# A change to a kernel

A Trainium2 kernel in raw Bass. Each change is traced through the code before it is run; then its result is given, and at the end why.

## The inputs

From the reference program:

~~~python
kernel_name = 'mk_gnn_resnorm_d2_gnn_r8_9c3471'
~~~

The reference program's inputs, by name, type and shape:

~~~text
x: float32 [6250, 256]
src: int32 [100000]
dst: int32 [100000]
edge_attr_64: float32 [100000, 64]
L0_gnn_eps: float32 []
L0_gnn_ee_w1: float32 [64, 256]
L0_gnn_ee_b1: float32 [256]
L0_gnn_ee_w2: float32 [256, 256]
L0_gnn_ee_b2: float32 [256]
L0_gnn_w1: float32 [256, 1024]
L0_gnn_b1: float32 [1024]
L0_gnn_g1: float32 [1024]
L0_gnn_be1: float32 [1024]
L0_gnn_w2: float32 [1024, 1024]
L0_gnn_b2: float32 [1024]
L0_gnn_g2: float32 [1024]
L0_gnn_be2: float32 [1024]
L0_gnn_w3: float32 [1024, 256]
L0_gnn_b3: float32 [256]
L0_gnn_bn_g: float32 [256]
L0_gnn_bn_b: float32 [256]
L1_gnn_W: float32 [256, 256]
L1_gnn_att: float32 [4, 128]
~~~

## The kernel

This version passes the check below. Parts that the changes do not touch are left out, as marked.

~~~python
from contextlib import ExitStack
import concourse.bass as bass
from concourse import mybir
ALU = mybir.AluOpType
ACT = mybir.ActivationFunctionType
AX = mybir.AxisListType
F32 = mybir.dt.float32
I32 = mybir.dt.int32
BF16 = mybir.dt.bfloat16
F32R = mybir.dt.float32r
P = 128
N_NODES, N_EDGES = 6250, 100000
D, EDIM, EMB, H = 256, 64, 256, 1024
HEADS, C = 4, 64
NODE_TILES = -(-N_NODES // P)
EDGE_TILES = -(-N_EDGES // P)
BATCH = 7
UNIT = 2
AHEAD = 4
GROUP = 6
PAD_TILES = 2 * AHEAD * GROUP
ALL_TILES = EDGE_TILES + PAD_TILES
B_HIGH, B_LOW = 64, 96
TILE_ROWS = -(-EDGE_TILES // P)
GROW = C + 1
# ... lines 26 to 31 stand in the diff
LN_EPS = 1e-5
SLOPE = 0.2
DEN_EPS = 1e-16
MANY = 1 << 20
COUNT_ROW = {UNIT: 1, GROUP: 3}
class Chain:
    def __init__(self, eng, sem):
        self.eng, self.sem, self.base, self.count = eng, sem, None, 0
    def note(self, ins):
        self.count += 1
        ins.then_inc(self.sem, 1)
        return self.count
    def reach(self, count):
        self.eng.wait_ge(self.sem, count if self.base is None else self.base + count)
    def step(self, ins):
        self.reach(self.note(ins))
    def enter(self):
        self.reg = self.eng.alloc_register(f"{self.sem.name}_count")
        self.eng.reg_mov(self.reg, self.count)
        self.before = self.count
    def begin(self):
        self.base, self.count = self.eng.snap(self.reg, min_val=0, max_val=MANY * 64), 0
    def end(self):
        self.eng.reg_add(self.reg, self.reg, self.count)
    def leave(self, trips):
        self.count, self.base = self.before + trips * self.count, None
class Walk:
    def __init__(self, eng, plan, name, size=UNIT):
        self.eng, self.plan, self.size = eng, plan, size
        self.row = COUNT_ROW[size]
        self.tile = eng.alloc_register(f"{name}_tile")
        self.node = eng.alloc_register(f"{name}_node")
        self.left = eng.alloc_register(f"{name}_left")
        eng.reg_mov(self.node, 0)
        eng.reg_load(self.tile, plan[0:1, 0, 0:1])
        eng.reg_load(self.left, plan[0:1, self.row, 0:1])
    def place(self):
        return (self.eng.snap(self.tile, min_val=0, max_val=ALL_TILES - self.size),
                self.eng.snap(self.node, min_val=0, max_val=NODE_TILES))
    def advance(self):
        eng = self.eng
        eng.reg_add(self.tile, self.tile, self.size)
        eng.reg_add(self.left, self.left, -1)
        with eng.If_eq(self.left, 0):
            eng.reg_add(self.node, self.node, 1)
            node = eng.snap(self.node, min_val=0, max_val=NODE_TILES)
# ... lines 78 to 97 stand in the diff
def bass_gnn_resnorm(nc, x, srcT, dstT, dst_rows, eaT, eps, ee_w1, ee_b1, ee_w2, ee_b2, w1, b1, g1T,
                     be1T, w2, b2, g2T, be2T, w3, b3, bn_g, bn_b, gat_wT, att_src, att_dst, out):
    with ExitStack() as ctx:
        def sb(name, shape, dt=F32):
            return ctx.enter_context(nc.sbuf_tensor(name, shape, dt))
        in_phase = []
        def phase_sem(name):
            in_phase.append(nc.alloc_semaphore(name))
            return in_phase[-1]
        def end_phase():
            nc.clear_and_free_semaphores(in_phase)
            nc.all_engine_barrier()
            in_phase.clear()
        table = nc.dram_tensor("wh_table", (NODE_TILES * P, TABLE), F32, kind="Internal").ap()
        x1_dram = nc.dram_tensor("x1_rows", (NODE_TILES * P, D), F32, kind="Internal").ap()
        plan = sb("plan", [1, 5, NODE_TILES + 1], I32)
# ... lines 114 to 141 left out
        SUM1 = HEADS * GROW
        sum1 = sums[:, 0:(NODE_TILES + 1) * SUM1].rearrange("p (b f) -> p b f", f=SUM1)
        SPARE = (NODE_TILES + 1) * SUM1
        ARENA = 7000
        def phase_arena(own, columns=ARENA):
            arenas.append(f"arena{len(arenas)}")
            return own.enter_context(nc.sbuf_tensor(arenas[-1], [P, columns], F32))
# ... lines 149 to 164 left out
        with ExitStack() as own:
# ... lines 166 to 185 left out
            ACT_ZEROS = sums.shape[1] - (sums.shape[1] - POOL_ZEROS) // 2 // P * P
            block = own.enter_context(nc.Block())
            @block.scalar
            def _(act):
                act.wait_ge(iota_made, 1)
                to = sums[:, ACT_ZEROS:].rearrange("p (n e) -> p n e", e=P)
                nc.scalar.activation(to, iota_row[:, :].rearrange("p (o e) -> p o e", o=1).to_broadcast(
                    [P, to.shape[1], P]), ACT.Copy, scale=0.0)
            def every_partition(row, n):
                return row.rearrange("(o n) -> o n", o=1).to_broadcast([P, n])
            @block.sync
            def _(sp):
# ... lines 198 to 202 left out
                for row in (B_HIGH, B_LOW):
                    sp.dma_start(ee_b1_raw[row:row + 1, :], ee_b1.rearrange("(o n) -> o n", o=1)).then_inc(loaded, 16)
# ... lines 205 to 207 left out
                for to, of in [(ee_w2s, ee_w2), (w1s, w1), (w2s, w2), (w3s, w3), (gat_w, gat_wT)]:
                    sp.dma_start(to[:, :, :], of.rearrange("(k p) n -> p k n", p=P)).then_inc(weights_in, 16)
                for to, of in [(g1s, g1T), (be1s, be1T), (g2s, g2T), (be2s, be2T)]:
                    sp.dma_start(to[:, :], of).then_inc(weights_in, 16)
                for to, of in [(b1_all, b1), (b2_all, b2), (ee_b2_all, ee_b2), (b3_all, b3),
                               (bn_g_all, bn_g), (bn_b_all, bn_b), (att_s, att_src), (att_d, att_dst)]:
                    sp.dma_start(to[:, :], every_partition(of, to.shape[1])).then_inc(weights_in, 16)
            @block.gpsimd
            def _(pool):
# ... lines 217 to 235 left out
                g.partition_all_reduce(ranges_all, ranges, P, bass.bass_isa.ReduceOp.max).then_inc(reduced, 1)
            @block.vector
            def _(dve):
# ... lines 239 to 245 left out
                chain.step(v.tensor_scalar(dst_neg, dst_f, 0.0, 1.0e6, ALU.is_lt, ALU.mult))
                chain.step(v.tensor_tensor(dst_neg, dst_neg, dst_f, ALU.add))
# ... lines 248 to 250 left out
                v.tensor_scalar(tile_back, tile_no, -1.0, FAR, ALU.mult, ALU.add)
                chain.step(v.tensor_scalar(tile_no, tile_no, 1.0, None, ALU.add))
                for c in range(TILE_ROWS):
                    chain.step(v.tensor_scalar(above, base_hi, lo[:, c:c + 1], None, ALU.is_ge))
                    chain.step(v.scalar_tensor_tensor(meets, base_lo, hi[:, c:c + 1], above, ALU.is_le, ALU.mult))
                    v.scalar_tensor_tensor(ranges[:, 0, :], meets, tile_back[:, c:c + 1], ranges[:, 0, :],
                                           ALU.mult, ALU.max)
                    chain.step(v.scalar_tensor_tensor(ranges[:, 1, :], meets, tile_no[:, c:c + 1],
                                                      ranges[:, 1, :], ALU.mult, ALU.max))
# ... lines 260 to 262 left out
                chain.step(v.tensor_scalar(firsts[0:1, :], r[:, 0, :], -1.0, FAR, ALU.mult, ALU.add))
                v.tensor_scalar(plan[0:1, 0, 0:NODE_TILES], firsts[0:1, :], float(EDGE_TILES), None, ALU.min)
                chain.step(v.scalar_tensor_tensor(counts[0:1, :], r[:, 0, :], -FAR, r[:, 1, :], ALU.add, ALU.add))
                v.memset(plan[0:1, 0, NODE_TILES:], EDGE_TILES)
                for size, times, shift in ((UNIT, 1.0, 1), (GROUP, DIV_GROUP, 16)):
                    row = COUNT_ROW[size]
                    chain.step(v.tensor_scalar(wanted[0:1, :], counts[0:1, :], 1.0, float(size - 1), ALU.max,
                                               ALU.add))
                    chain.step(v.tensor_scalar(counts_i[0:1, 0:NODE_TILES], wanted[0:1, :], times, None, ALU.mult))
                    chain.step(v.tensor_scalar(plan[0:1, row, 0:NODE_TILES], counts_i[0:1, 0:NODE_TILES], shift,
                                               None, ALU.logical_shift_right))
                    v.memset(plan[0:1, row, NODE_TILES:], MANY)
                    chain.step(v.tensor_reduce(total[0:1, :], plan[0:1, row, 0:NODE_TILES], AX.X, ALU.add))
                    chain.step(v.tensor_scalar(counts_i[0:1, 0:1], total[0:1, :], float(AHEAD - 1), None, ALU.add))
                    chain.step(v.tensor_scalar(plan[0:1, row + 1, 0:1], counts_i[0:1, 0:1], 2, None,
                                               ALU.logical_shift_right))
                v.memset(sums[:, 0:POOL_ZEROS], 0.0)
        with ExitStack() as own:
# ... lines 281 to 283 left out
            def _(dve):
# ... lines 285 to 288 left out
                v.tensor_tensor(ee_whl[EDIM:, :], ee_w1_raw[EDIM:, :], ee_whl[EDIM:, :].bitcast(F32), ALU.subtract)
# ... lines 290 to 292 left out
                v.tensor_tensor(ee_whb[low, :], ee_b1_raw[low, :], ee_whb[low, :].bitcast(F32), ALU.subtract)
                v.tensor_scalar(self_row[:, 0:EMB], self_row[:, 0:EMB], 0.0, None, ALU.max)
                v.memset(self_row[:, EMB:], 1.0)
                v.tensor_scalar(eps2[:, :], eps2[:, :], 2.0, None, ALU.add)
                v.tensor_copy(ident_bf[:, :], ident[:, :])
        first.close()
        with ExitStack() as own:
            arena, at = phase_arena(own, ARENA - 2 * 2 * UNIT * P), [0]
            xg = take(arena, at, [AHEAD * UNIT, D])
            hid = take(arena, at, [2, UNIT, (EMB + 2)])
            ea = take(arena, at, [AHEAD, UNIT * P])
            ea_high, ea_low = [own.enter_context(nc.sbuf_tensor(name, [P, 2, UNIT * P], F32R))
                               for name in ("ea_high", "ea_low")]
            hits = take(arena, at, [AHEAD, UNIT, P])
            rel = take(arena, at, [2, UNIT])
            idx = [own.enter_context(nc.sbuf_tensor(f"idx{u}", [P, UNIT], I32)) for u in range(AHEAD)]
            ps_hid = [own.enter_context(nc.psum_tensor(f"ps_hid{i}", [P, UNIT, EMB], F32)) for i in range(2)]
            ps_sum = [own.enter_context(nc.psum_tensor(f"ps_sum{i}", [P, 2, 512], F32)) for i in range(2)]
            def many(name, n=AHEAD):
                return [phase_sem(f"{name}{i}") for i in range(n)]
            ea_in, xg_in = [many("ea_in"), many("ea_in_again")], many("xg_in", AHEAD * UNIT)
            high_set, low_set = many("high_set"), many("low_set")
            rel_set, hits_set = many("rel_set"), many("hits_set")
            hid_mm, hid_set, sum_mm, sum_out = many("hid_mm"), many("hid_set"), many("sum_mm"), many("sum_out")
            ones_set = phase_sem("ones_set")
            idx_set = many("idx_set")
            block = own.enter_context(nc.Block())
            @block.sync
            def _(sp):
                rounds, walk = Rounds(sp, plan, "ea"), Walk(sp, plan, "ea")
                def load(p):
                    tile, _ = walk.place()
                    rounds.seen(low_set, p - AHEAD)
                    for q in range(2):
                        sp.dma_start(ea[q * EDIM:(q + 1) * EDIM, p % AHEAD, :],
                                     eaT[:, bass.ds(tile * P, UNIT * P)]).then_inc(ea_in[q][p % AHEAD], 16)
# ... lines 329 to 338 left out
            def _(pool):
                g = nc.gpsimd
                for s in idx_set:
                    pool.sem_inc(s, 1)
                rounds, walk = Rounds(pool, plan, "xg"), Walk(pool, plan, "xg")
                def index(p):
                    tile, _ = walk.place()
                    rounds.seen(sum_mm, p - AHEAD)
                    g.tensor_copy(idx[p % AHEAD][:, :], src_cols[:, bass.ds(tile, UNIT)]).then_inc(
                        idx_set[p % AHEAD], 1)
                def gather(p):
                    rounds.seen(idx_set, p)
                    walk.advance()
                    for k in range(UNIT):
                        g.indirect_dma_start(xg[:, UNIT * (p % AHEAD) + k, :], None, x,
                                             bass.IndirectOffsetOnAxis(ap=idx[p % AHEAD][:, k:k + 1], axis=0)
                                             ).then_inc(xg_in[UNIT * (p % AHEAD) + k], 16)
# ... lines 356 to 365 left out
                for k in range(UNIT):
                    pool.wait_ge(xg_in[k], pool.snap(rounds.trips * 16) + 16)
            @block.scalar
            def _(act):
                for s in hid_set + high_set:
                    act.sem_inc(s, 1)
                rounds = Rounds(act, plan, "hid")
# ... lines 373 to 394 left out
            def _(pe):
                for s in hid_mm + sum_mm:
                    pe.sem_inc(s, 1)
                rounds = Rounds(pe, plan, "mm")
                def hidden(p):
# ... lines 400 to 402 left out
                    for k in range(UNIT):
# ... lines 404 to 406 left out
                        mm = nc.tensor.matmul(ps_hid[p % 2][:, k, :], ea_low[:, p % 2, tile], ee_whb[:, :],
                                              start=False, stop=True)
                    mm.then_inc(hid_mm[p % AHEAD], 1)
                pe.wait_ge(ones_set, 1)
                hidden(0)
                with pe.Fori(0, rounds.trips):
                    rounds.begin()
                    for u in range(AHEAD):
# ... lines 415 to 418 left out
                        for k in range(UNIT):
# ... lines 420 to 422 left out
                            mm = nc.tensor.matmul(ps_sum[u % 2][:, 1, 0:EMB + 2], hits[:, u, k, :],
                                                  hid[:, u % 2, k, :], start=(k == 0), stop=(k == UNIT - 1))
                        mm.then_inc(sum_mm[u], 1)
                    rounds.end()
            @block.vector
            def _(dve):
                v = nc.vector
                for s in hits_set + sum_out + low_set + rel_set:
                    dve.sem_inc(s, 1)
# ... lines 432 to 435 left out
                before = dve.alloc_register("node_before")
                def low(p):
                    rounds.seen(high_set, p)
                    rounds.seen(hid_mm, p - 2)
                    v.tensor_tensor(ea_low[0:EDIM, p % 2, :], ea[0:EDIM, p % AHEAD, :],
                                    ea_high[0:EDIM, p % 2, :].bitcast(F32), ALU.subtract).then_inc(
                                        low_set[p % AHEAD], 1)
                def compare(p):
                    rounds.seen(hits_set, p - 2)
                    tile, node = walk.place()
                    v.tensor_tensor(rel[:, p % 2, :], dst_cols[:, bass.ds(tile, UNIT)],
                                    node_base[:, bass.ds(node, 1)].to_broadcast([P, UNIT]),
                                    ALU.subtract).then_inc(rel_set[p % AHEAD], 1)
# ... lines 449 to 452 left out
                    for k in range(UNIT):
                        ins = v.tensor_scalar(hits[:, p % AHEAD, k, :], iota_row[:, :], rel[:, p % 2, k:k + 1],
                                              None, ALU.is_equal)
                    ins.then_inc(hits_set[p % AHEAD], 1)
# ... lines 457 to 462 left out
                with dve.Fori(0, rounds.trips):
                    rounds.begin()
                    for u in range(AHEAD):
                        node = compare(u + 1)
# ... lines 467 to 469 left out
                        to = sum0[:, bass.ds(node, 1), :].rearrange("p a f -> p (a f)")
# ... lines 471 to 473 left out
                        v.tensor_tensor(to[:, D + EMB:], to[:, D + EMB:], ps_sum[u % 2][:, 1, EMB:EMB + 1],
                                        ALU.add).then_inc(sum_out[u], 1)
# ... lines 476 to 492 left out
def node_mlp(nc, env):
    e, phase_sem = env, env["phase_sem"]
    take, sum0 = e["take"], e["sum0"]
    KH, KD = H // P, D // P
    STEPS = 5
    with ExitStack() as own:
        def sem(name):
            return phase_sem(name)
        def ps(name, shape):
            return own.enter_context(nc.psum_tensor(name, shape, F32))
        arena, at = e["phase_arena"](own), [0]
# ... lines 504 to 523 left out
        (xa_in, xc_in, edge_set, edge_t, edge_c, e_mm, h_set, h_t, h_c, a1_mm, a1_out, a1_set, a1_n,
         a1_t, a1_c, a2_mm, a2_out, a2_set, a2_n, a2_t, a2_c, y_mm, x1_set, x1_t, x1_c, wh_mm, wh_set,
         x1_stored, wh_stored, xc_used, h0_used, steps, a1_var, a2_var, y_var, y_set, x1_var, x1_fac,
         parts_set, pool_steps) = [sem(f"s_{n}") for n in (
# ... lines 528 to 530 left out
        def pipeline(eng, body, chain=None, last=NODE_TILES):
# ... lines 532 to 535 left out
            with eng.Fori(STEPS - 1, last) as i:
                i = eng.snap(i, min_val=STEPS - 1, max_val=last - 1)
# ... lines 538 to 550 left out
        def rows(dram, i):
            return dram[bass.ds(i * P, P), :]
# ... lines 553 to 577 left out
        def _(pool):
            g, chain = nc.gpsimd, Chain(pool, pool_steps)
            def edges(i):
# ... lines 581 to 583 left out
                g.tensor_tensor(edge_sum, sum0[:, bass.ds(i, 1), D:].rearrange("p a f -> p (a f)"),
                                e["self_row"][:, :], ALU.add).then_inc(edge_set, 1)
# ... lines 586 to 588 left out
            def parts(t):
                no_change = e["powers"][:, 3:4].to_broadcast([P, HEADS])
                pool.wait_ge(wh_set, t + 1)
                chain.step(g.tensor_tensor(wh_parts[:, 0:HEADS], wh_scores, no_change, ALU.add))
                chain.step(g.tensor_tensor(rest, wh_scores, wh_parts[:, 0:HEADS], ALU.subtract))
                chain.step(g.tensor_tensor(wh_parts[:, HEADS:2 * HEADS], rest, no_change, ALU.add))
                g.tensor_tensor(wh_parts[:, 2 * HEADS:], rest, wh_parts[:, HEADS:2 * HEADS],
                                ALU.subtract).then_inc(parts_set, 1)
# ... lines 597 to 612 left out
        def _(pe):
            t_ = nc.tensor
            ident = e["ident"]
            def turn(to, of, n):
                for k in range(n):
                    mm = t_.transpose(to[:, k * P:(k + 1) * P], of[:, k * P:(k + 1) * P], ident[:, :])
                return mm
            def product(to, rowsT, weights, n):
                for k in range(n):
                    mm = t_.matmul(to, rowsT[:, k, :], weights[:, k, :], start=(k == 0), stop=(k == n - 1))
                return mm
# ... lines 624 to 626 left out
            def body(i):
# ... lines 628 to 633 left out
                if runs(i, 1):
# ... lines 635 to 638 left out
                    for n in range(2):
                        mm = product(ps_1[:, n, :], hT, e["w1s"][:, :, half(n)], KD)
                    mm.then_inc(a1_mm, 1)
# ... lines 642 to 681 left out
        def _(act):
            a = nc.scalar
            def scaled(to, scale, shift):
                for k in range(KH):
                    ins = a.activation(to[:, k, :], ps_n[:, k, :], ACT.Relu, bias=shift[:, k:k + 1],
                                       scale=scale[:, k:k + 1])
                return ins
            def copied(to, of):
                return a.activation(to.rearrange("p k n -> p (k n)"), of, ACT.Copy)
# ... lines 691 to 729 left out
        def _(dve):
            v, chain = nc.vector, Chain(dve, steps)
            def wide(t, first, mm, of, bias, a, st, mv, turned, read, aggregated):
                dve.wait_ge(mm, t + 1)
                if not first:
                    dve.wait_ge(turned, t)
                ins = v.tensor_tensor(a.rearrange("p (n f) -> p n f", n=2), of[:, :, :],
                                      bias.rearrange("p (n f) -> p n f", n=2), ALU.add)
                ins.then_inc(read, 1)
                dve.wait_ge(read, t + 1)
                for n in range(2):
                    ins = v.bn_stats(st[:, n, :], a[:, n * 512:(n + 1) * 512])
                chain.step(ins)
# ... lines 743 to 749 left out
            def body(i):
                if runs(i, 3):
                    wide(i - 3, not past(i, 3), a2_mm, ps_2, e["b2_all"][:, :], a2, st2, mv2, a2_t, a2_out, a2_var)
                if runs(i, 4):
                    t = i - 4
                    dve.wait_ge(y_mm, t + 1)
                    chain.step(v.tensor_tensor(y, ps_x[:, 0, :], e["b3_all"][:, :], ALU.add))
                    dve.wait_ge(xc_in, (t + 1) * 16)
                    chain.step(v.tensor_tensor(y, y, xc, ALU.add))
# ... lines 759 to 761 left out
                if runs(i, 4):
                    t = i - 4
                    dve.wait_ge(y_set, t + 1)
                    chain.step(v.tensor_scalar(y, y, mvx[:, 2:3], mvx[:, 3:4], ALU.mult, ALU.add))
                    chain.step(v.tensor_tensor(y, y, e["bn_g_all"][:, :], ALU.mult))
                    chain.step(v.tensor_tensor(y, y, e["bn_b_all"][:, :], ALU.add))
                    v.scalar_tensor_tensor(y, y, 0.0, xc, ALU.max, ALU.add).then_inc(xc_used, 1)
                    dve.wait_ge(xc_used, t + 1)
                    narrow(y, x1_var)
                if runs(i, 0):
# ... lines 772 to 775 left out
                    chain.step(v.scalar_tensor_tensor(h0, xa, e["eps2"][:, 0:1],
                                                      sum0[:, bass.ds(i, 1), 0:D].rearrange("p a f -> p (a f)"),
                                                      ALU.mult, ALU.add))
                    v.scalar_tensor_tensor(h0, e["ee_b2_all"][:, :], edge_sum[:, EMB:EMB + 1], h0,
                                           ALU.mult, ALU.add).then_inc(h0_used, 1)
                if runs(i, 4):
# ... lines 782 to 786 left out
                    v.tensor_scalar(x1, y, mvx[:, 2:3], mvx[:, 3:4], ALU.mult, ALU.add).then_inc(x1_set, 1)
                if runs(i, 0):
                    dve.wait_ge(h0_used, i + 1)
                    dve.wait_ge(e_mm, i + 1)
                    v.tensor_tensor(h0, ps_e[:, 1, :], h0, ALU.add).then_inc(h_set, 1)
                if runs(i, 4):
# ... lines 793 to 796 left out
                    v.tensor_copy(wh[:, :, 0:C], ps_x[:, 0, :].rearrange("p (h c) -> p h c", h=HEADS))
                    chain.step(v.tensor_tensor(prod, ps_x[:, 0, :], e["att_d"][:, :], ALU.mult))
                    chain.step(v.tensor_reduce(e["score_dst"][:, bass.ds(t, 1), :],
                                               prod.rearrange("p (o h c) -> p o h c", o=1, h=HEADS), AX.X, ALU.add))
                    chain.step(v.tensor_tensor(prod, ps_x[:, 0, :], e["att_s"][:, :], ALU.mult))
                    v.tensor_reduce(wh_scores.rearrange("p (h o) -> p h o", o=1),
                                    prod.rearrange("p (h c) -> p h c", h=HEADS), AX.X, ALU.add).then_inc(wh_set, 1)
            pipeline(dve, body, chain)
def attention(nc, env):
    e, phase_sem = env, env["phase_sem"]
    take, sums, sum1, plan = e["take"], e["sums"], e["sum1"], e["plan"]
    src_cols, dst_cols, ident = e["src_cols"], e["dst_cols"], e["ident"]
    with ExitStack() as own:
        def many(name, n=AHEAD):
            return [phase_sem(f"{name}{i}") for i in range(n)]
        def ps(name, shape, dt=F32):
            return own.enter_context(nc.psum_tensor(name, shape, dt))
        at = [e["SPARE"]]
        rows = take(sums, at, [AHEAD * GROUP * TABLE])
        rows_by_slot = rows.rearrange("p (t c) -> p t c", c=TABLE)
        whg = rows_by_slot[:, :, 0:HEADS * GROW].rearrange("p t (h c) -> p t h c", h=HEADS)
        parts = rows.bitcast(BF16).rearrange("p (t c) -> p t c", c=2 * TABLE)[:, :, 2 * HEADS * GROW:]
# ... lines 819 to 821 left out
        arena, at = e["phase_arena"](own), [0]
# ... lines 823 to 826 left out
        flat = take(arena, at, [P]).bitcast(BF16).rearrange("p (g n) -> p g n", n=P)
        partsT = take(arena, at, [P]).bitcast(BF16).rearrange("p (g n) -> p g n", n=P)
        where = take(arena, at, [GROUP, HEADS])
        idle = take(arena, at, [1])
        tile_top = take(arena, at, [GROUP, HEADS])
        top, zt = take(arena, at, [HEADS]), take(arena, at, [HEADS])
        node_z = take(arena, at, [2, 2 * HEADS])
        fall, shrink = take(arena, at, [2, HEADS]), take(arena, at, [2, HEADS])
        ze, zp = take(arena, at, [GROUP, HEADS]), take(arena, at, [2 * GROUP, HEADS])
        idx = [own.enter_context(nc.sbuf_tensor(f"gidx{u}", [P, GROUP], I32)) for u in range(AHEAD)]
        ps_top = [ps(f"ps_top{i}", [P, HEADS, P]) for i in range(BANKS)]
        ps_parts = ps("ps_parts", [P, P], BF16)
        ps_miss = ps("ps_miss", [P, GROUP, P], BF16)
# ... lines 840 to 853 stand in the diff
        def slot(p, n=AHEAD):
            return slice(GROUP * (p % n), GROUP * (p % n) + GROUP)
        @block.gpsimd
        def _(pool):
            g = nc.gpsimd
            for s in rel_set + idx_set:
                pool.sem_inc(s, 1)
            rounds, walk = Rounds(pool, plan, "whg", GROUP), Walk(pool, plan, "whg", GROUP)
            def prepare(p):
                u = p % AHEAD
                rounds.seen(miss_set, p - AHEAD)
                rounds.seen(half_mm, p - AHEAD)
                tile, node = walk.place()
                g.tensor_copy(idx[u][:, :], src_cols[:, bass.ds(tile, GROUP)]).then_inc(idx_set[u], 1)
                g.tensor_tensor(rel[:, u, :], dst_cols[:, bass.ds(tile, GROUP)],
                                e["node_base"][:, bass.ds(node, 1)].to_broadcast([P, GROUP]),
                                ALU.subtract).then_inc(rel_set[u], 1)
                rounds.seen(idx_set, p)
                walk.advance()
                for k in range(GROUP):
                    if k == HALF:
                        rounds.seen(att_mm, p - AHEAD)
                        g.tensor_tensor(idle, e["powers"][:, 0:1], e["powers"][:, 0:1], ALU.add)
                    g.indirect_dma_start(rows_by_slot[:, GROUP * u + k, :], None,
                                         e["table"], bass.IndirectOffsetOnAxis(ap=idx[u][:, k:k + 1], axis=0)
                                         ).then_inc(whg_in[GROUP * u + k], 16)
            for p in range(AHEAD):
                prepare(p)
            with pool.Fori(0, rounds.trips):
                rounds.begin()
                for u in range(AHEAD):
                    prepare(u + AHEAD)
                rounds.end()
            for n in range(AHEAD * GROUP):
                pool.wait_ge(whg_in[n], pool.snap(rounds.trips * 16) + 16)
        @block.scalar
        def _(act):
# ... lines 891 to 897 stand in the diff
                rounds.seen(att_mm, p - AHEAD)
                a.activation(hits[:, slot(p), :], miss[:, slot(p, 2), :], ACT.Copy, bias=1.0,
                             scale=-1.0).then_inc(hits_set[s], 1)
                rounds.seen(turned, p)
                rounds.seen(node_mm, p - 2)
                a.activation(hitsT[:, slot(p, 2), :], ps_miss[:, :, :], ACT.Copy, bias=1.0,
                             scale=-1.0).then_inc(hitsT_set[s], 1)
            def flatten(p):
                for k in range(GROUP):
                    rounds.landed(whg_in, p, k)
                rounds.seen(parts_turned, p - 2)
                a.activation(flat[:, p % 2, 0:PART_ROWS].rearrange("p (k c) -> p k c", k=GROUP),
# ... lines 910 to 916 stand in the diff
                rounds.seen(fall_set, p)
                rounds.seen(att_out, p - 2)
                a.activation(shrink[:, p % 2, :], fall[:, p % 2, :], ACT.Exp).then_inc(shrink_set[p % AHEAD], 1)
            def weights(p):
                rounds.seen(zp_set, p)
                a.activation(whg[:, slot(p), :, C:GROW].rearrange("p k h c -> p k (h c)"),
                             zp[:, slot(p, 2), :], ACT.Exp).then_inc(p_set[p % AHEAD], 1)
            def weigh(p, first, behind):
                if p < 0:
                    return
                if first == 0:
                    rounds.seen(p_set, p)
                for k in range(first, behind):
                    for h in range(HEADS):
                        row = whg[:, GROUP * (p % AHEAD) + k, h, :]
# ... lines 932 to 938 stand in the diff
                    weights(p - 1)
# ... lines 940 to 948 stand in the diff
            turned_parts(0)
            part(0)
            part(1)
            with act.Fori(0, rounds.trips):
                rounds.begin()
                for u in range(AHEAD):
                    part(u + 2)
                rounds.end()
# ... lines 957 to 965 stand in the diff
                rounds.seen(zp_set, p - 1)
                for k in range(GROUP):
                    mm = t.matmul(ps_node[:, k, :], hitsT[:, GROUP * (p % 2) + k, :], node_z[:, p % 2, :],
                                  start=True, stop=True)
                mm.then_inc(node_mm[p % AHEAD], 1)
            def turn_misses(p):
                rounds.seen(miss_set, p)
                rounds.seen(hitsT_set, p - 1)
                for k in range(GROUP):
                    mm = t.transpose(ps_miss[:, k, :], miss[:, GROUP * (p % 2) + k, :], ident_bf[:, :])
                mm.then_inc(turned[p % AHEAD], 1)
            def turn_parts(p):
                rounds.seen(flat_set, p)
                rounds.seen(partsT_set, p - 1)
                t.transpose(ps_parts[0:PART_ROWS, :], flat[:, p % 2, 0:PART_ROWS], ident_bf[:, :]).then_inc(
                    parts_turned[p % AHEAD], 1)
            def spread(p, k):
# ... lines 983 to 999 stand in the diff
                    rounds.seen(att_out, p - 2)
                at = GROUP * (p % AHEAD) + k
                mm = t.matmul(ps_sum[p % 2][:, :, :], hits[:, at, :], whg[:, at, :, :],
                              start=(k == 0), stop=(k == GROUP - 1))
                if k == HALF - 1:
                    mm.then_inc(half_mm[p % AHEAD], 1)
                if k == GROUP - 1:
                    mm.then_inc(att_mm[p % AHEAD], 1)
            def part(p):
                if p >= 1:
                    nodes(p - 1)
                for k in range(GROUP):
                    spread(p, k)
                    if p >= 2 and BANKS - 1 <= k < GROUP - 1:
                        add_up(p - 2, HALF + k - BANKS + 1)
                turn_misses(p + 1)
                turn_parts(p + 1)
                if p >= 1:
                    for k in range(HALF):
                        add_up(p - 1, k)
            turn_misses(0)
            turn_parts(0)
            pe.wait_ge(ones_set, 1)
            part(0)
            part(1)
            with pe.Fori(0, rounds.trips):
                rounds.begin()
                for u in range(AHEAD):
                    part(u + 2)
                rounds.end()
# ... lines 1030 to 1036 stand in the diff
            chain.step(v.tensor_reduce(where, ident[:, 0:PART_ROWS].rearrange(
                "p (k r h) -> p k h r", r=PARTS, h=HEADS), AX.X, ALU.add))
# ... lines 1039 to 1045 stand in the diff
                dve.reg_mov(nodes[n], 0)
            iota_row = e["iota_row"]
            def state(tensor, node):
                return tensor[:, bass.ds(node, 1), :].rearrange("p a h -> p (a h)")
            def misses(p):
# ... lines 1051 to 1057 stand in the diff
                                ALU.not_equal).then_inc(miss_set[p % AHEAD], 1)
# ... lines 1059 to 1067 stand in the diff
                dve.reg_mov(nodes[0], walk.node)
                to_sum = dve.snap(nodes[2], min_val=0, max_val=NODE_TILES)
                walk.advance()
# ... lines 1071 to 1111 stand in the diff
            part(1)
            chain.enter()
            with dve.Fori(0, rounds.trips):
                rounds.begin()
                chain.begin()
                for u in range(AHEAD):
                    part(u + 2)
                chain.end()
                rounds.end()
def output_norm(nc, env):
    e, phase_sem, take, sum1 = env, env["phase_sem"], env["take"], env["sum1"]
    with ExitStack() as own:
        def sem(name):
            return phase_sem(name)
        arena, at = e["phase_arena"](own), [0]
# ... lines 1127 to 1132 left out
        x1_in = [sem("x1_in0"), sem("x1_in1")]
        stored = [sem("stored0"), sem("stored1")]
        low_set, exp_set, var_set, res_set, normed, steps, pool_steps = [
            sem(f"f_{n}") for n in "low exp var res normed steps pool_steps".split()]
# ... lines 1137 to 1140 left out
        def batch(dram, i):
            return dram[bass.ds(i * BATCH * P, BATCH * P), :].rearrange("(t p) d -> p t d", p=P)
        @block.sync
        def _(sp):
# ... lines 1145 to 1151 left out
            with sp.Fori(0, BATCHES // 2 - 1) as j:
                j = sp.snap(j, min_val=0, max_val=BATCHES // 2 - 2)
# ... lines 1154 to 1162 left out
        def halves(eng, body, chain=None):
# ... lines 1164 to 1167 left out
            with eng.Fori(1, BATCHES // 2) as j:
                j = eng.snap(j, min_val=1, max_val=BATCHES // 2 - 1)
# ... lines 1170 to 1186 left out
        def _(act):
            def body(i, q, j):
# ... lines 1189 to 1191 left out
                for n in range(BATCH):
                    ins = nc.scalar.activation(res[:, q, n, :], res[:, q, n, :], ACT.Identity,
                                               bias=mv[:, q, n, 3:4], scale=mv[:, q, n, 2:3])
                ins.then_inc(normed, 1)
            halves(act, body)
        @block.vector
        def _(dve):
            v, chain = nc.vector, Chain(dve, steps)
            def body(i, q, j):
                s = sum1[:, bass.ds(i * BATCH, BATCH), :].rearrange("p a (h c) -> p (a h) c", h=HEADS)
                chain.step(v.tensor_scalar(den, s[:, :, C:GROW].rearrange("p h c -> p (h c)"), DEN_EPS, None,
                                           ALU.add))
                chain.step(v.reciprocal(den, den))
                chain.step(v.tensor_tensor(high.rearrange("p (h c) -> p h c", c=C), s[:, :, 0:C],
                                           den.rearrange("p (h c) -> p h c", c=1).to_broadcast(
                                               [P, BATCH * HEADS, C]), ALU.mult))
# ... lines 1208 to 1211 left out
                row = res[:, q, :, :].rearrange("p t d -> p (t d)")
                chain.step(v.scalar_tensor_tensor(row, high, 0.0, x1[:, q, :, :].rearrange("p t d -> p (t d)"),
                                                  ALU.max, ALU.add))
                dve.wait_ge(exp_set, i + 1)
                chain.step(v.scalar_tensor_tensor(row, low, -1.0, row, ALU.add, ALU.add))
                for n in range(BATCH):
                    ins = v.bn_stats(st[:, n, :], res[:, q, n, :])
                chain.step(ins)
                v.memset(idle, 0.0)
                for n in range(BATCH):
                    ins = v.bn_aggr(mv[:, q, n, 0:2], st[:, n, :])
                ins.then_inc(var_set, 1)
            halves(dve, body, chain)
def kernel(**inputs):
# ... lines 1226 to 1235 left out
    arrays = {
# ... lines 1237 to 1249 left out
        "att_src": a["L1_gnn_att"][:, :C].reshape(-1), "att_dst": a["L1_gnn_att"][:, C:].reshape(-1),
# ... lines 1251 to 1261 left out
~~~

## The check

Each version is built for the chip and then run in the instruction-level simulator with its race detector on. The run must end, and the outputs must be finite and agree with the reference within bounds. A version can fail by a data race, a semaphore race, a deadlock, NaN or inf, wrong values, a read of memory that it has not written, or a refusal by the build. The simulator fills memory that was never written with NaN and refuses most reads of bytes that still belong to an earlier tile.

## Change 1, to the kernel above

~~~diff
--- before.py
+++ after.py
@@ -26,6 +26,7 @@
 PARTS = 3
 TABLE = HEADS * GROW + HEADS * PARTS // 2
 BIG = 2.0 ** 100
+VECTOR_TILES = 1
 BANKS = 3
 DIV_GROUP = float(65536 // GROUP + 1)
 FAR = 1000.0
@@ -78,20 +79,24 @@
             eng.reg_load(self.tile, self.plan[0:1, 0, bass.ds(node, 1)])
             eng.reg_load(self.left, self.plan[0:1, self.row, bass.ds(node, 1)])
 class Rounds:
-    def __init__(self, eng, plan, name, size=UNIT):
-        self.eng, self.name, self.size = eng, name, size
+    def __init__(self, eng, plan, name, size=UNIT, by_tile=False):
+        self.eng, self.name, self.size, self.by_tile = eng, name, size, by_tile
         self.reg = eng.alloc_register(f"{name}_round")
         eng.reg_mov(self.reg, 1)
         self.trips = eng.value_load(plan[0:1, COUNT_ROW[size] + 1, 0:1], min_val=1, max_val=MANY)
-        self.now = [1, 2, 3]
+        self.now, self.tiles = [1, 2, 3], [0, size, 2 * size]
     def begin(self):
         n = self.eng.snap(self.reg, min_val=1, max_val=MANY)
         self.now = [n, self.eng.snap(n + 1), self.eng.snap(n + 2)]
+        if self.by_tile:
+            before = self.eng.snap(n * self.size - self.size, min_val=0, max_val=MANY * self.size)
+            self.tiles = [before] + [self.eng.snap(before + self.size * m) for m in (1, 2)]
     def end(self):
         self.eng.reg_add(self.reg, self.reg, 1)
-    def seen(self, sems, at, k=None):
-        sem = sems[at % AHEAD] if k is None else sems[self.size * (at % AHEAD) + k]
-        self.eng.wait_ge(sem, self.now[1 + at // AHEAD])
+    def seen(self, sems, at):
+        self.eng.wait_ge(sems[at % AHEAD], self.now[1 + at // AHEAD])
+    def seen_tile(self, sems, at, k):
+        self.eng.wait_ge(sems[at % AHEAD], self.tiles[1 + at // AHEAD] + (k + 1))
     def landed(self, sems, at, k=None):
         sem = sems[at % AHEAD] if k is None else sems[self.size * (at % AHEAD) + k]
         self.eng.wait_ge(sem, self.now[at // AHEAD] * 16)
@@ -840,14 +845,15 @@
         ps_node = ps("ps_node", [P, GROUP, 2 * HEADS])
         ps_sum = [ps(f"ps_att{i}", [P, HEADS, GROW]) for i in range(2)]
         whg_in = many("whg_in", AHEAD * GROUP)
-        top_mm, top_read = many("g_topmm", AHEAD * GROUP), many("g_topread", AHEAD * GROUP)
+        top_mm, top_read = many("g_topmm"), many("g_topread")
         (rel_set, idx_set, miss_set, hits_set, turned, parts_turned, flat_set, partsT_set, hitsT_set, node_set,
-         fall_set, shrink_set, node_mm, zp_set, p_set, half_weighed, weighed, half_mm, att_mm, att_out) = [many(n) for n in (
+         fall_set, shrink_set, node_mm, zp_set, p_set, half_weighed, weighed, vector_weighed, half_mm, att_mm, att_out) = [many(n) for n in (
             "g_rel g_idx g_miss g_hits g_turned g_pturned g_flat g_partsT g_hitsT g_node g_fall g_shrink "
-            "g_nodemm g_zp g_p g_hweighed g_weighed g_halfmm g_attmm g_attout").split()]
+            "g_nodemm g_zp g_p g_hweighed g_weighed g_vweighed g_halfmm g_attmm g_attout").split()]
         ident_bf = e["ident_bf"]
         ones_set = phase_sem("g_ones")
         HALF = GROUP // 2
+        ACT_TILES = GROUP - VECTOR_TILES
         PART_ROWS = GROUP * PARTS * HEADS
         steps = phase_sem("g_steps")
         block = own.enter_context(nc.Block())
@@ -891,7 +897,7 @@
             a = nc.scalar
             for s in hits_set + hitsT_set + shrink_set + p_set + half_weighed + weighed + flat_set + partsT_set:
                 act.sem_inc(s, 1)
-            rounds = Rounds(act, plan, "weigh", GROUP)
+            rounds = Rounds(act, plan, "weigh", GROUP, by_tile=True)
             def hit(p):
                 s = p % AHEAD
                 rounds.seen(miss_set, p)
@@ -910,7 +916,7 @@
                              parts[:, slot(p), :], ACT.Copy).then_inc(flat_set[p % AHEAD], 1)
             def turned_parts(p):
                 rounds.seen(parts_turned, p)
-                rounds.seen(top_mm, p - 2, GROUP - 1)
+                rounds.seen_tile(top_mm, p - 2, GROUP - 1)
                 a.activation(partsT[0:PART_ROWS, p % 2, :], ps_parts[0:PART_ROWS, :], ACT.Copy).then_inc(
                     partsT_set[p % AHEAD], 1)
             def shrinks(p):
@@ -932,7 +938,7 @@
                         ins = a.activation(row[:, 0:C], row[:, 0:C], ACT.Copy, scale=row[:, C:GROW])
                     if k == HALF - 1:
                         ins.then_inc(half_weighed[p % AHEAD], 1)
-                    if k == GROUP - 1:
+                    if k == ACT_TILES - 1:
                         ins.then_inc(weighed[p % AHEAD], 1)
             def part(p):
                 if p >= 1:
@@ -940,9 +946,9 @@
                     shrinks(p - 1)
                 weigh(p - 1, 0, HALF)
                 flatten(p + 1)
-                weigh(p - 1, HALF, GROUP - 1)
+                weigh(p - 1, HALF, ACT_TILES - 1)
                 turned_parts(p + 1)
-                weigh(p - 1, GROUP - 1, GROUP)
+                weigh(p - 1, ACT_TILES - 1, ACT_TILES)
                 hit(p + 1)
             flatten(0)
             hit(0)
@@ -957,9 +963,11 @@
         @block.tensor
         def _(pe):
             t = nc.tensor
-            for s in turned + parts_turned + top_mm + node_mm + half_mm + att_mm:
+            for s in top_mm:
+                pe.sem_inc(s, GROUP)
+            for s in turned + parts_turned + node_mm + half_mm + att_mm:
                 pe.sem_inc(s, 1)
-            rounds = Rounds(pe, plan, "att", GROUP)
+            rounds = Rounds(pe, plan, "att", GROUP, by_tile=True)
             def nodes(p):
                 rounds.seen(node_set, p)
                 rounds.seen(hitsT_set, p)
@@ -983,17 +991,18 @@
                 if k == 0:
                     rounds.seen(partsT_set, p)
                     rounds.seen(miss_set, p)
-                rounds.seen(top_read, p if k >= BANKS else p - 1, (k - BANKS) % GROUP)
+                rounds.seen_tile(top_read, p if k >= BANKS else p - 1, (k - BANKS) % GROUP)
                 to = ps_top[k % BANKS]
                 t.matmul(to[:, :, :], miss[:, GROUP * (p % 2) + k, :], minus_big.rearrange(
                     "p (o n) -> p o n", o=1).to_broadcast([P, HEADS, P]), start=True, stop=False)
                 for h in range(HEADS):
                     mm = t.matmul(to[:, h, :], ones[0:PART_ROWS, HEADS * k + h, :], partsT[0:PART_ROWS, p % 2, :],
                                   start=False, stop=(h == HEADS - 1))
-                mm.then_inc(top_mm[GROUP * (p % AHEAD) + k], 1)
+                mm.then_inc(top_mm[p % AHEAD], 1)
             def add_up(p, k):
                 if k == HALF:
                     rounds.seen(weighed, p)
+                    rounds.seen(vector_weighed, p)
                 if k == 0:
                     rounds.seen(half_weighed, p)
                     rounds.seen(hits_set, p)
@@ -1030,7 +1039,9 @@
         @block.vector
         def _(dve):
             v, chain = nc.vector, Chain(dve, steps)
-            for s in miss_set + top_read + node_set + fall_set + zp_set + att_out:
+            for s in top_read:
+                dve.sem_inc(s, GROUP)
+            for s in vector_weighed + miss_set + node_set + fall_set + zp_set + att_out:
                 dve.sem_inc(s, 1)
             v.memset(sum1, 0.0)
             v.tensor_scalar(minus_big, ident_bf[:, :], -BIG, None, ALU.mult)
@@ -1039,7 +1050,7 @@
             v.tensor_copy(ones, where.rearrange("p k h -> p (k h)").rearrange("p (n o) -> p n o", o=1).to_broadcast(
                 [P, GROUP * HEADS, P])).then_inc(ones_set, 1)
             dve.wait_ge(ones_set, 1)
-            rounds = Rounds(dve, plan, "top", GROUP)
+            rounds = Rounds(dve, plan, "top", GROUP, by_tile=True)
             walk = Walk(dve, plan, "top", GROUP)
             nodes = [dve.alloc_register(f"node_{n}") for n in range(3)]
             for n in range(3):
@@ -1051,7 +1062,7 @@
                 rounds.seen(rel_set, p)
                 rounds.seen(turned, p - 2)
                 rounds.seen(hits_set, p - 2)
-                rounds.seen(top_mm, p - 2, GROUP - 1)
+                rounds.seen_tile(top_mm, p - 2, GROUP - 1)
                 v.tensor_tensor(miss[:, slot(p, 2), :],
                                 iota_row[:, :].rearrange("p (o n) -> p o n", o=1).to_broadcast([P, GROUP, P]),
                                 rel[:, p % AHEAD, :].rearrange("p (g o) -> p g o", o=1).to_broadcast([P, GROUP, P]),
@@ -1059,9 +1070,9 @@
             def tops(p):
                 q, s = p % 2, p % AHEAD
                 for k in range(GROUP):
-                    rounds.seen(top_mm, p, k)
+                    rounds.seen_tile(top_mm, p, k)
                     v.tensor_reduce(tile_top[:, k, :], ps_top[k % BANKS][:, :, :], AX.X, ALU.max).then_inc(
-                        top_read[GROUP * s + k], 1)
+                        top_read[s], 1)
                 _, node = walk.place()
                 dve.reg_mov(nodes[2], nodes[1])
                 dve.reg_mov(nodes[1], nodes[0])
@@ -1071,41 +1082,62 @@
                 score, z = state(e["score_dst"], node), state(e["z_max"], node)
                 rounds.seen(node_mm, p - 2)
                 v.tensor_tensor(node_z[:, q, HEADS:], score, score, ALU.max)
-                rounds.seen(top_read, p, GROUP - 1)
+                rounds.seen_tile(top_read, p, GROUP - 1)
                 chain.step(v.tensor_reduce(top, tile_top.rearrange("p k h -> p h k"), AX.X, ALU.max))
                 chain.step(v.tensor_tensor(top, top, score, ALU.add))
                 chain.step(v.scalar_tensor_tensor(zt, top, SLOPE, top, ALU.mult, ALU.max))
                 v.tensor_tensor(node_z[:, q, 0:HEADS], z, zt, ALU.max).then_inc(node_set[s], 1)
+                return to_sum, z
+            def falls(p, z):
+                q, s = p % 2, p % AHEAD
                 rounds.seen(node_set, p)
                 rounds.seen(shrink_set, p - 2)
                 v.tensor_tensor(fall[:, q, :], z, node_z[:, q, 0:HEADS], ALU.subtract).then_inc(fall_set[s], 1)
+            def keep_top(p, z):
                 rounds.seen(fall_set, p)
-                chain.step(v.tensor_tensor(z, z, node_z[:, q, 0:HEADS], ALU.max))
-                return to_sum
-            def exponents(p):
+                chain.step(v.tensor_tensor(z, z, node_z[:, p % 2, 0:HEADS], ALU.max))
+            def exponents(p, node):
                 rounds.seen(node_mm, p)
-                chain.step(v.tensor_tensor(ze, whg[:, slot(p), :, C:GROW].rearrange("p k h c -> p k (h c)"),
-                                           ps_node[:, :, HEADS:], ALU.add))
-                chain.step(v.scalar_tensor_tensor(ze, ze, SLOPE, ze, ALU.mult, ALU.max))
-                chain.step(v.tensor_tensor(ze, ze, ps_node[:, :, 0:HEADS], ALU.subtract))
+                step = chain.note(v.tensor_tensor(ze, whg[:, slot(p), :, C:GROW].rearrange("p k h c -> p k (h c)"),
+                                                  ps_node[:, :, HEADS:], ALU.add))
+                accumulate(p - 2, node, 0)
+                chain.reach(step)
+                step = chain.note(v.scalar_tensor_tensor(ze, ze, SLOPE, ze, ALU.mult, ALU.max))
+                accumulate(p - 2, node, 1)
+                chain.reach(step)
+                step = chain.note(v.tensor_tensor(ze, ze, ps_node[:, :, 0:HEADS], ALU.subtract))
+                accumulate(p - 2, node, 2)
+                chain.reach(step)
                 rounds.seen(p_set, p - 2)
                 v.tensor_scalar(zp[:, slot(p, 2), :], ze, 0.0, None, ALU.min).then_inc(zp_set[p % AHEAD], 1)
-            def accumulate(p, node):
-                rounds.seen(att_mm, p)
-                rounds.seen(shrink_set, p)
-                rounds.seen(att_out, p - 1)
-                to = sum1[:, bass.ds(node, 1), :].rearrange("p a (h c) -> p (a h) c", h=HEADS)
-                for h in range(HEADS):
-                    ins = v.scalar_tensor_tensor(to[:, h, :], to[:, h, :], shrink[:, p % 2, h:h + 1],
-                                                 ps_sum[p % 2][:, h, :], ALU.mult, ALU.add)
-                ins.then_inc(att_out[p % AHEAD], 1)
+                accumulate(p - 2, node, 3)
+            def weigh(p):
+                rounds.seen(p_set, p)
+                for k in range(ACT_TILES, GROUP):
+                    row = whg[:, GROUP * (p % AHEAD) + k, :, :]
+                    ins = v.tensor_tensor(row[:, :, 0:C], row[:, :, 0:C],
+                                          row[:, :, C:GROW].to_broadcast([P, HEADS, C]), ALU.mult)
+                ins.then_inc(vector_weighed[p % AHEAD], 1)
+            def accumulate(p, node, h):
+                if p < 0:
+                    return
+                if h == 0:
+                    rounds.seen(att_mm, p)
+                    rounds.seen(shrink_set, p)
+                    rounds.seen(att_out, p - 1)
+                to = sum1[:, bass.ds(node, 1), h * GROW:(h + 1) * GROW].rearrange("p a c -> p (a c)")
+                ins = v.scalar_tensor_tensor(to, to, shrink[:, p % 2, h:h + 1], ps_sum[p % 2][:, h, :],
+                                             ALU.mult, ALU.add)
+                if h == HEADS - 1:
+                    ins.then_inc(att_out[p % AHEAD], 1)
             def part(p):
+                node, z = tops(p)
+                misses(p + 2)
+                falls(p, z)
                 if p >= 1:
-                    exponents(p - 1)
-                node = tops(p)
-                misses(p + 2)
-                if p >= 2:
-                    accumulate(p - 2, node)
+                    weigh(p - 1)
+                keep_top(p, z)
+                exponents(p, node)
             misses(0)
             misses(1)
             part(0)
~~~

### Trace

1. Hunks in order.
 - `VECTOR_TILES = 1` is added.
 - `Rounds` gets `by_tile`, `self.tiles` and `seen_tile`; `seen` loses its `k`.
 - `top_mm` and `top_read` shrink from 24 semaphores each to 4; `vector_weighed` (4) is new; `ACT_TILES` = 5.
 - ACT: `by_tile=True`; `turned_parts` uses `seen_tile`; `weigh` ends at tile 4, and `part` splits it 0..2, 3, 4.
 - PE: `top_mm` starts at GROUP; `spread` waits and increments per tile; `add_up` also waits for `vector_weighed`.
 - DVE setup: `top_read` starts at GROUP, `vector_weighed` at 1, and Rounds is by tile.
 - DVE `misses` and `tops`: tile waits; `tops` now ends at `node_set` and returns `to_sum, z`.
 - DVE: new `falls`, `keep_top` and `weigh`. `exponents` interleaves `accumulate` by head. `part` becomes tops(p), misses(p+2), falls(p), weigh(p-1), keep_top(p), exponents(p).

2. Tile counts. Outside the loop `self.tiles` is [0, 6, 12]. For p = 0, k = 0, DVE waits for `top_mm[0]` >= 6+1 = 7, which is the initial 6 plus the first matmul. For p-2 = -2, k = 5, the index is -1//4 = -1, so the wait is 0+6 = 6, met by the initial value. In trip n, `before` = 6n-6. Trip 1 gives [0, 6, 12]. At p = 5, k = 2 the wait on `top_mm[1]` is 12+3 = 15: 6 initial, 6 from part 1, 3 from part 5. Middle trip n = 10 gives [54, 60, 66]; p = 5, k = 5 waits for 72, which is 6 + 6·11 (p%4 = 1 has been visited 11 times). The counts agree.

3. Can another increment meet a tile wait on a shared semaphore? After the initial GROUP from `pe.sem_inc`, every `top_mm` increment comes from PE matmuls, and the Trainium skill's TensorE page says matmuls complete in program order. Every `top_read` increment comes from DVE, whose queue is strict FIFO. The next use of the same semaphore is four parts later, so the (k+1)th increment is the one waited for. Closed by `mm.then_inc(top_mm[p % AHEAD], 1)`.

4. `spread` at k = 0 waits for `top_read` of p-1, tile (0-3)%6 = 3, the last reader of bank 0; k = 3 waits for tile 0 of p. With 3 banks and 6 tiles these are the right readers. Closed.

5. ACT/DVE split of weights. ACT covers 0..2, 3 and 4, with `half_weighed` at k = 2 and `weighed` at k = 4. DVE covers `range(5, 6)`. The DVE operand `row[:, :, 0:C]` is [P, 4, 64] and the factor is [P, 4, 1] broadcast, all fp32 SBUF, legal for `tensor_tensor`. Its exponentials come from ACT `weights(p)`, ordered by `rounds.seen(p_set, p)`. The PE reader of tile 5 waits for `vector_weighed` at k = HALF. The re-gather of tiles 3..5 waits for `att_mm` of p-4. These accesses are ordered.

6. Head-wise `accumulate`. Heads 0..3 of `sum1` are disjoint 65-column slices. The previous group's last head is waited for by `rounds.seen(att_out, p - 1)` at h = 0, and `att_out` increments at h = 3. `chain.note` and `chain.reach` count 1, 2, 3 with no other chain note between them, because `accumulate` notes nothing. The step that rewrites `ze` waits for the step that produced it. Closed.

7. `falls` and `keep_top`. `fall` is written after `node_set(p)` and `shrink_set(p-2)`; `z` is overwritten after `fall_set(p)`, and `chain.step` orders it before the next `tops`. Register `nodes[2]` is snapped in `tops` before use. Closed.

8. Moved `exponents`. Previously part(p) ran `exponents(p - 1)`, waiting for `node_mm` of p-1. Now part(p) runs `exponents(p, node)`, whose first line is `rounds.seen(node_mm, p)`. Which PE instruction raises it? Only `mm.then_inc(node_mm[p % AHEAD], 1)` in `nodes(p)`, called from the PE `part` as `if p >= 1: nodes(p - 1)`. So `node_mm(p)` is raised at the start of PE part(p+1).

9. Can PE reach part(p+1) while DVE sits in part(p) for a middle p? PE part(p) needs `weighed(p-2)`, `vector_weighed(p-2)` (DVE part p-1), `miss_set(p+1)` (DVE part p-1), `flat_set(p+1)` (ACT part p), `half_weighed(p-1)` (ACT part p, after `zp_set(p-1)` from DVE part p-1) and `att_out(p-3)` (DVE part p-1). Then `nodes(p)` needs `node_set(p)` from `tops(p)`, `hitsT_set(p)` from ACT part p-1, and `zp_set(p-1)`. DVE `weigh(p-1)` before it needs `p_set(p-1)` from the start of ACT part p. None depends on DVE `exponents(p)`, so middle parts progress.

10. The last part. PE runs part(0), part(1) and then T trips of `part(u + 2)`, so its last part is p = 4T+1. After `rounds.end()` the PE block ends; the next printed line is `@block.vector`. Its last `nodes` call is therefore `nodes(4T)`. DVE runs part(0), part(1) and the same T trips, since both read `plan[0:1, COUNT_ROW[GROUP] + 1]`. Its last part is also 4T+1 and it calls `exponents(4T+1)`.

11. Values. In trip T, DVE has `now` = [T, T+1, T+2]. At u = 3, p = 5, so p//4 = 1 and the wait is `node_mm[1]` >= T+2. Increments of `node_mm[1]`: 1 from the initial `pe.sem_inc`, then absolute parts 1, 5, ..., 4T-3, which is T of them. Total T+1. For T = 1: `nodes(1)` only, value 2 against a wait for 3. The wait can never be met.

12. Does anything else raise `node_mm`? The PE prologue gives 1 to each, and `many` made the semaphores for this phase only. No DVE or ACT line increments them. At p = 4 of the last trip DVE waits for `nodes(4T)`, which PE's last part does issue, so only the final wait fails. DVE never leaves its block and the kernel does not finish.

13. Weighing. Tile counts, weight ownership and head-wise accumulation close. The extra `exponents` call on the final part wants a `nodes` that PE never issues. This holds for every T and every schedule, and no printed access is unordered before it. The forecast is a hang at the last group of the attention phase.

Verdict before the run: it deadlocks (chance of passing: 3 in 100).

### Result

The version deadlocked.

~~~text
DeadlockException: Deadlock detected!
simulate(): machine quiescent with 6 timeline(s) still parked — deadlock:
  The program has branches, so an instruction said to be still to come may never run.
  Core 0: DVE is stuck at I-4671 (TensorTensor, kernel.py:1101): g_nodemm1 (Sem181) is 41 and must be >= 42. Everything found on this core that adds to it has run; PE I-3645 (Matmult, kernel.py:976) is the last in program order.
  Core 0: ACT is stuck at I-4725 (EventSemaphore): barrier_Pool_Activation_PE_DVE_SP_release (Sem97) is 0 and must be >= 1. PL I-4734 (EventSemaphore, just before kernel.py:113) would add 4, but comes 1 instruction after I-4733, where PL is stuck; 2 more instructions would add to it.
  Core 0: PE is stuck at I-4727 (EventSemaphore): barrier_Pool_Activation_PE_DVE_SP_release (Sem97) is 0 and must be >= 1. PL I-4734 (EventSemaphore, just before kernel.py:113) would add 4, but comes 1 instruction after I-4733, where PL is stuck; 2 more instructions would add to it.
  Core 0: SP is stuck at I-4731 (EventSemaphore): barrier_Pool_Activation_PE_DVE_SP_release (Sem97) is 0 and must be >= 1. PL I-4734 (EventSemaphore, just before kernel.py:113) would add 4, but comes 1 instruction after I-4733, where PL is stuck; 2 more instructions would add to it.
  Core 0: PL is stuck at I-4733 (EventSemaphore, just before kernel.py:113): barrier_Pool_Activation_PE_DVE_SP_gather (Sem96) is 3 and must be >= 4. DVE I-4728 (Drain) would add 1, but comes 20 instructions after I-4671, where DVE is stuck; 8 more instructions would add to it.
~~~

## Trying a fix

Steps 8, 10 and 11 found this. `g_nodemm1` at 41 against 42 gives T = 40: DVE part 161 waits inside `exponents` for `nodes(161)`, whereas the PE `part(161)` issues only `nodes(160)`. The cure is to issue `nodes(p)` within PE part p; `exponents(p - 1)` placed after `weigh(p - 1)` would deadlock.

~~~diff
--- before.py
+++ after.py
@@ -1016,6 +1016,4 @@
                     mm.then_inc(att_mm[p % AHEAD], 1)
             def part(p):
-                if p >= 1:
-                    nodes(p - 1)
                 for k in range(GROUP):
                     spread(p, k)
@@ -1024,4 +1022,5 @@
                 turn_misses(p + 1)
                 turn_parts(p + 1)
+                nodes(p)
                 if p >= 1:
                     for k in range(HALF):
~~~

PE now issues `nodes` for parts 0 to 4T+1, so `node_mm[1]` reaches T+2. At that place `node_set(p)` needs only this part's `spread` results, `hitsT_set(p)` comes from ACT part p-1, and `zp_set(p - 1)` from DVE part p-1, so no cycle appears. For p = 0 the initial value meets the wait for p-1. The waits that guard `ps_node`, `hitsT` and `node_z` are unchanged. The remaining risk is a race or wrong value that the hang hid. Chance of passing: 88 in 100.

The patched version passed the check.

The run confirms the count and the place of `nodes(p)`, without a run on a chip. The patch cures the fault and keeps the change. PE now waits for `node_set(p)` before `add_up(p - 1, k)` for k below HALF, which does not need it. The forecast's "needs only this part's `spread` results" is false: `tops(p)` also waits for `node_mm` of p-2 and follows `exponents(p - 1)` on DVE.

## Why change 1 failed

The rule comes from the code: a wait for at least a count is met only if some instruction supplies the last increment, in the last part as well as in the middle ones. Before the change the lag in DVE's `exponents(p - 1)` matched the lag in PE's `nodes(p - 1)`, so both ended at 4T. A chip would hang too by the same count, since no instruction in the program adds the missing one; not run.

The trace in hindsight. The forecast was right. Steps 8, 10 and 11 decided it: the moved wait, the last parts on both engines, and the final count.

Step 6 has a false number: "count 1, 2, 3". Within a part, `tops` takes three chain steps and `keep_top` one before `exponents`. In the first part of a trip the `exponents` notes are therefore 5, 6 and 7. Its conclusion stands, because `accumulate` notes nothing. Step 2 has a slip as well: for p-2 = -2 the quotient is -2//4 = -1, not "-1//4", and the index into `self.tiles` is 1 + (-1) = 0. The wait for 6 is right.

Step 9's claim that middle parts progress is borne out, since DVE stopped only at its last part. The deciding lines are all printed. The trace named no second fault, and the patched version showed none.

To carry over. When a consumer or its producer in a software-pipelined loop is moved to another part, compare the last index it waits for with the last index its producer issues on the other engine. Middle trips can balance while the final increment is never issued.
